# A change to a kernel

A Trainium2 kernel in raw Bass. Each change is traced through the code before it is run; then its result is given, and at the end why.

## The inputs

From the reference program:

~~~python
kernel_name = 'mk_decoder_postln_d1_seqx_r4_e0d5b6'
~~~

The reference program's inputs, by name, type and shape:

~~~text
x: float32 [2, 1024, 256]
ctx_1024: float32 [2, 77, 256]
mask_BxSxS2_ik1: int32 [2, 1024, 77]
L0_attn_Wq: float32 [256, 256]
L0_attn_Wk: float32 [256, 256]
L0_attn_Wv: float32 [256, 256]
L0_xattn_Wq: float32 [256, 256]
L0_xattn_bq: float32 [256]
L0_xattn_Wk: float32 [256, 256]
L0_xattn_bk: float32 [256]
L0_xattn_Wv: float32 [256, 256]
L0_xattn_bv: float32 [256]
L0_xattn_Wo: float32 [256, 256]
L0_xattn_bo: float32 [256]
L0_ffn_Wg: float32 [256, 8]
L0_ffn_bg: float32 [8]
L0_ffn_W1: float32 [8, 256, 512]
L0_ffn_b1: float32 [8, 512]
L0_ffn_W2: float32 [8, 512, 256]
L0_ffn_b2: float32 [8, 256]
L0_ffn_gamma: float32 [256]
L0_ffn_beta: float32 [256]
~~~

## The kernel

This version passes the check below. Parts that the changes do not touch are left out, as marked.

~~~python
from contextlib import ExitStack
import concourse.bass as bass
from concourse import mybir
ALU = mybir.AluOpType
ACT = mybir.ActivationFunctionType
AX_X = mybir.AxisListType.X
F32 = mybir.dt.float32
BF16 = mybir.dt.bfloat16
I32 = mybir.dt.int32
U32 = mybir.dt.uint32
P = 128
B, S, D = 2, 1024, 256
H, HD = 16, 16
SC = 77
NE, F = 8, 512
NT = B * S // P
C2 = D // P
TG = B * S // 512
GH = 4
NG = H // GH
NGRP = B * NG
KT = S // P
UNITS = 2 * NGRP
STEPS = KT * GH
VW = 32
PR = 8
EPS = 1e-5
INV4 = 0.25
MASKED = -4.0e9
NO_CAP = 3.0e38
SR = 4
FAR = 3
# ... lines 33 to 38 stand in the diff
    _s = 0
    while _s < SC:
        _r = _h * SC + _s
        _n = min(SC - _s, P - _r % P)
        V_RUNS.append((_h, _s, _n, _r // P, _r % P))
        _s += _n
MAXROW = 96
KROWS = 98
AHEAD = 8
AHEAD0 = 3
Q_BLOCKS = ((0, 0, 3), (48, 0, 2), (80, 0, 1))
K_BLOCKS = ((0, 0, 3), (48, 1, 2), (80, 2, 1))
EC = 17
MASK_STEPS = 9
SOON = 14
LATE = 6
LOADS = len(Q_BLOCKS) + len(K_BLOCKS)
FC = F // P
HT = NT // 2
HB = (2 * S + NE * (P - 1)) // P
XROWS = HB * P
FILLS = 4
XB, YB = 8, 6
XW = D + 2
RING = 4
LEAD = 6
FREE = 320
def build(nc, t):
    with ExitStack() as ctx:
        def sb(name, shape, dt=F32):
            return ctx.enter_context(nc.sbuf_tensor(name, shape, dt))
        def sem(name):
            return ctx.enter_context(nc.semaphore(name))
        bank = [ctx.enter_context(nc.psum_tensor(f"bank{i}", [P, 512], F32)) for i in range(4, 8)]
        quad = ctx.enter_context(nc.psum_tensor("quad", [P, 4, 512], F32))
        bank = [quad[:, i, :] for i in range(4)] + [b[:, :] for b in bank]
        scratch = {w: nc.dram_tensor(f"{w}_parts", (2 * B, 3, HD, 2 * GH * S), BF16, kind="Internal").ap()
                   for w in "qk"}
        w1d = nc.dram_tensor("w1_split", (P, 2 * C2 * FC, NE, P), BF16, kind="Internal").ap()
        w2d = nc.dram_tensor("w2_split", (P, FC, NE, 2 * D), BF16, kind="Internal").ap()
        xs = [nc.dram_tensor(f"x_sorted{h}", (XROWS, XW), F32, kind="Internal").ap() for h in range(2)]
        ys = [nc.dram_tensor(f"y_tokens{h}", (2 * S, D), F32, kind="Internal").ap() for h in range(2)]
        ident = sb("ident", [P, P])
        ident16 = sb("ident16", [P, P], BF16)
        block8 = sb("block8", [P, 8])
        iota = sb("iota", [P, HB])
        slots = sb("slots", [P, NT])
        before = sb("before", [P, P])
        before16 = sb("before16", [P, P], BF16)
        ones16 = sb("ones16", [P, P], BF16)
        wqkv = sb("wqkv", [P, 3, C2, D])
        w_in = {n: wqkv[:, i, :, :] for i, n in enumerate(("wq", "wk", "wv"))}
        w_in.update({n: sb(n, [P, C2, D]) for n in ("cwq", "cwk", "cwv", "cwo")})
# ... lines 92 to 102 left out
        ctxT = context.enter_context(nc.sbuf_tensor("ctxT", [P, C2, B * SC], F32))
        k2T = context.enter_context(nc.sbuf_tensor("k2T", [P, 2, B * SC], F32))
        v2 = context.enter_context(nc.sbuf_tensor("v2", [SC, B, D], F32))
# ... lines 106 to 126 left out
        kbd = sb("kbd", [P, B, 2, 8, SC])
        vbd = sb("vbd", [P, B, 2, VC, P])
        xbeta = [kbd[:, :, :, :, :].rearrange("p b h e s -> p (b h e s)"), vbd[:, :, :, :, :].rearrange("p b h c q -> p (b h c q)")]
        xbeta = [v[:, 0:HT * D].rearrange("p (n d) -> p n d", d=D) for v in xbeta]
        cap = sb("cap", [P, NT, SC])
        maski = cap[:, :, :].bitcast(I32)
        power = sb("power", [P, NT])
        rows = {n: sb(f"{n}_row", [P, D]) for n in ("cbv", "cbo", "gamma", "beta")}
        cbq, cbk = sb("cbq", [P, 2]), sb("cbk", [P, 2])
# ... lines 136 to 175 left out
        q2T = sb2("q2T", [P, 2, 512])
        sc2 = sb2("sc2", [P, SR, H, SC])
# ... lines 178 to 180 left out
        pT = sb2("pT", [P, 2, VC, 512])
# ... lines 182 to 194 left out
        loaded = {n: sem(n) for n in ("const_loaded", "soon_loaded", "late_loaded")}
        w_loaded = [sem(f"w_loaded{i}") for i in range(3)]
        xT_loaded = [sem(f"xT_loaded{i}") for i in range(TG)]
        qk_ready, hi_done, rest_done, mid_done, parts_done, low_done = map(sem, ("qk_ready", "hi_done", "rest_done", "mid_done", "parts_done", "low_done"))
        parts_stored = [sem(f"parts_stored{i}") for i in range(RING)]
        v_ready, v_done, v_zeroed = sem("v_ready"), sem("v_done"), sem("v_zeroed")
        ones_set = sem("ones_set")
        stack_loaded = [sem(f"stack_loaded{i}") for i in range(2)]
        max_ready, max_taken = sem("max_ready"), sem("max_taken")
        neg_hi, neg_parts, neg_turned, neg_rows = map(sem, ("neg_hi", "neg_parts", "neg_turned", "neg_rows"))
        neg_loaded = sem("neg_loaded")
        scores_ready, probs_ready, probs_used = map(sem, ("scores_ready", "probs_ready", "probs_used"))
        o_copied, o_turned, o_recip, o_normed = map(sem, ("o_copied", "o_turned", "o_recip", "o_normed"))
        out_stored = sem("out_stored")
        mask_step = sem("mask_step")
        cross_ready, k2_done, v2_done = sem("cross_ready"), sem("k2_done"), sem("v2_done")
        chain, root_wanted, root_done = map(sem, ("chain", "root_wanted", "root_done"))
        last_shifted, last_divided = sem("last_shifted"), sem("last_divided")
        x1_done, x1_turned, x1T_done, x1b_done = map(sem, ("x1_done", "x1_turned", "x1T_done", "x1b_done"))
        v2_placed, v2_zeroed = sem("v2_placed"), sem("v2_zeroed")
        q2_ready, q2_done = sem("q2_ready"), sem("q2_done")
        s2_ready, s2_taken, s2_max, s2_shifted, p2_exp = map(sem, ("s2_ready", "s2_taken", "s2_max", "s2_shifted", "p2_exp"))
        s2_summed, s2_recip, p2_done, p2_turned, pT_done = map(sem, ("s2_summed", "s2_recip", "p2_done", "p2_turned", "pT_done"))
        o2_ready, o2T_done = sem("o2_ready"), sem("o2T_done")
        y2_ready, y2_done = sem("y2_ready"), sem("y2_done")
        x2_done, x2_turned, x2T_done, xrow_done, xlow_done = map(sem, ("x2_done", "x2_turned", "x2T_done", "xrow_done", "xlow_done"))
        logits_ready, gap_done, gap_exp, stat_done, mom_done = map(sem, ("logits_ready", "gap_done", "gap_exp", "stat_done", "mom_done"))
        pool_chain, xb_done = sem("pool_chain"), sem("xb_done")
        last_done = sem("last_done")
        logits_taken, constants_set, constants_done = sem("logits_taken"), sem("constants_set"), sem("constants_done")
        w_fetched = [sem("w1_fetched"), sem("w2_fetched")]
        out_done = sem("out_done")
        w_split, w_loaded_all, b2_loaded = map(sem, ("w_split", "w_loaded_all", "b2_loaded"))
        w_stored = [sem("w1_stored"), sem("w2_stored")]
        zeros_set = sem("zeros_set")
        filled, scattered = [sem(f"filled{h}") for h in range(2)], [sem(f"scattered{h}") for h in range(2)]
        chosen_done, ranks_ready, ranks_taken, row_done, start_done, tab_done = map(sem, ("chosen_done", "ranks_ready", "ranks_taken", "row_done", "start_done", "tab_done"))
        xb_loaded = [sem(f"xb_loaded{i}") for i in range(XB)]
        xb_turned, xbT_done = sem("xb_turned"), sem("xbT_done")
        h_ready, hid_done, hh_done, hl_done = map(sem, ("h_ready", "hid_done", "hh_done", "hl_done"))
        y_ready, y_begun, y_done = sem("y_ready"), sem("y_begun"), sem("y_done")
        ys_stored = [sem(f"ys_stored{i}") for i in range(YB)]
        yg_loaded = [sem(f"yg_loaded{i}") for i in range(HT // 2)]
        dest_done = sem("dest_done")
        mixed, normed = sem("mixed"), sem("normed")
        tile_loaded = [sem(f"tile_loaded{n}") for n in range(HT)]
        y_weighted, first_scaled, first_done = map(sem, ("y_weighted", "first_scaled", "first_done"))
        block = ctx.enter_context(nc.Block())
        ORDER = [(0, 0), (1, 0), (0, 1), (1, 1), (0, 2), (0, 3), (1, 2), (1, 3)]
        X1_BANK, Q2_BANK = [0, 6, 6, 6], [2, 6, 6, 6]
        START2 = (2, 3, 5)
        LOGITS = [bank[i][:, c:c + 4 * NE] for i, c in ((2, FREE), (2, FREE), (2, 0), (3, 0))]
        RANKS = [bank[3][:, c:c + (HT + 1) * NE].rearrange("p (n e) -> p n e", e=NE) for c in (FREE, 128)]
        Y_BANK = (6, 7)
        SCORED = (9, 13)
        X2_BANK = (6, 6, 0)
        BLOCKS = 2 * HB
        MIX = (HB + 5, HB + 12)
        FETCHED = HB + 9
        SPREAD1 = [5 + j // 2 if j < HT else 1 + j for j in range(2 * HT)]
        JOBS = [(g, w, half) for b in range(B) for half in range(2) for g in (2 * b, 2 * b + 1) for w in (0, 1)]
        QK_JOBS, V_JOBS, EARLY_JOBS = 4 * TG, 2 * TG, 8
        QK_BANK = [(4, 5, 0, 1)[n % 4] if n < EARLY_JOBS else 7 for n in range(QK_JOBS)]
        def job_of(u):
            n = EARLY_JOBS - 1 + u
            return n if EARLY_JOBS <= n < QK_JOBS else None
        V_BANK = [6 + m % 2 for m in range(V_JOBS)]
        def unit_slot(k):
            return (k // 2) % 2
        def await_outputs(eng, h):
            for i in range(YB):
                eng.wait_ge(ys_stored[i], 16 * len(range(i, (h + 1) * HB, YB)))
        def load_outputs(eng, h, i):
            src = ys[h][4 * P * i:4 * P * (i + 1), :].rearrange("(n p j) d -> p n (j d)", n=2, j=2)
            eng.dma_start(yg[:, 2 * i:2 * i + 2, :, :].rearrange("p n j d -> p n (j d)"), src).then_inc(yg_loaded[i], 16)
        def load_tile(eng, n):
            src = ys[1][2 * P * n:2 * P * (n + 1), :].rearrange("(p j) d -> p (j d)", j=2)
            eng.dma_start(yg[:, n, :, :].rearrange("p j d -> p (j d)"), src).then_inc(tile_loaded[n], 16)
        @block.sync
        def _(sp):
            sp.dma_start(w_in["wq"][:, :, :], t["wqT"].rearrange("(c p) n -> p c n", p=P)).then_inc(w_loaded[0], 16)
            def load_input(g):
                sp.dma_start(xT[:, :, g * 512:(g + 1) * 512],
                             t["xT"].rearrange("(c p) n -> p c n", p=P)[:, :, g * 512:(g + 1) * 512]).then_inc(xT_loaded[g], 16)
            for g in range(2):
                load_input(g)
                if g == 0:
                    for i, n in enumerate(("wk", "wv")):
                        sp.dma_start(w_in[n][:, :, :], t[n + "T"].rearrange("(c p) n -> p c n", p=P)).then_inc(w_loaded[i + 1], 16)
                    sp.dma_start(ident[:, :], t["ident"]).then_inc(loaded["const_loaded"], 16)
            def load_late():
                late = [(w_in[n][:, :, :], t[n].rearrange("(c p) n -> p c n", p=P)) for n in ("cwq", "cwo")]
                late += [(before[:, :], t["before"]), (b1[:, :, :], t["b1"].rearrange("e (c p) -> p e c", p=P)),
                         (maski, t["mask"].rearrange("(n p) s -> p n s", p=P)),
                         (xres[:, :, :], t["x"].rearrange("(n p) d -> p n d", p=P))]
                assert len(late) == LATE
                with nc.allow_non_contiguous_dma(reason="the small bias of the experts goes over the partitions"):
                    for dst, src in late:
                        sp.dma_start(dst, src).then_inc(loaded["late_loaded"], 16)
            def store_parts(n):
                g, w, half = JOBS[n]
                b, name = g // 2, "qk"[w]
                layout = {"q": "d (h j s) -> h j d s", "k": "d (j h s) -> h j d s"}[name]
                for part in range(3):
                    if part == 0:
                        sp.wait_ge(hi_done, n + 1)
                    elif part == 1:
                        sp.wait_ge(mid_done, n + 1)
                    elif n < 4:
# ... lines 304 to 309 left out
            def load_group(pair, slot):
                for i in range(RING):
                    sp.wait_ge(parts_stored[i], 48 * (pair + 1))
                for row, part, n in Q_BLOCKS:
                    src = scratch["q"][pair:pair + 1, part:part + n, :, :].rearrange("o r d (h g s) -> g (o r d) h s", h=2, g=2)[slot]
                    sp.dma_start(qstack[slot][row:row + n * HD, :, :, :].rearrange("p h j s -> p h (j s)"), src).then_inc(stack_loaded[slot], 16)
                for row, part, n in K_BLOCKS if pair + slot else ():
                    src = scratch["k"][pair:pair + 1, part:part + n, :, :].rearrange("o r d (g s) -> g (o r d) s", g=2)[slot]
                    sp.dma_start(kstack[slot][row:row + n * HD, :, :].rearrange("p j s -> p (j s)"), src).then_inc(stack_loaded[slot], 16)
# ... lines 319 to 336 left out
            for h, s0, n, c, row in V_RUNS:
                sp.dma_start(vbd[row:row + n, :, :, c, h * HD:(h + 1) * HD].rearrange("p b h d -> p (b h) d"),
                             v2[s0:s0 + n, :, :].rearrange("p b (h d) -> p (b h) d", h=2)[:, :, h * HD:(h + 1) * HD]).then_inc(v2_placed, 16)
# ... lines 340 to 396 left out
        def _(pe):
            def project(n, c):
                g, w, half = JOBS[n]
                if c == 0:
# ... lines 401 to 403 left out
                    elif 4 <= n < EARLY_JOBS:
                        pe.wait_ge(rest_done, n - 3)
                mm = pe.matmul(bank[QK_BANK[n]], w_in[("wq", "wk")[w]][:, c, half * P:half * P + P], xT[:, c, g * 512:g * 512 + 512],
                               start=(c == 0), stop=(c == C2 - 1))
                if c == C2 - 1:
                    mm.then_inc(qk_ready, 1)
            def project_v(m, steps):
                g, pair = m // 2, m % 2
                if steps[0] == 0:
# ... lines 413 to 419 left out
                    elif m == 5:
                        pe.wait_ge(v2_done, 1)
                for step in steps:
                    i, c = step // C2, step % C2
                    tok = g * 512 + (2 * pair + i) * P
                    mm = pe.matmul(bank[V_BANK[m]][:, i * D:(i + 1) * D], xT[:, c, tok:tok + P], w_in["wv"][:, c, :],
                                   start=(c == 0), stop=(c == C2 - 1))
                if step == 3:
                    mm.then_inc(v_ready, 1)
            def project_k2(half):
# ... lines 430 to 432 left out
                for c in range(C2):
                    mm = pe.matmul(bank[6][:, half * B * SC:(half + 1) * B * SC], w_in["cwk"][:, c, half * P:half * P + P], ctxT[:, c, :],
                                   start=(c == 0), stop=(c == C2 - 1))
                if half:
                    mm.then_inc(cross_ready, 1)
            def project_v2(b):
                for c in range(C2):
                    mm = pe.matmul(bank[7][0:SC, b * D:(b + 1) * D], ctxT[:, c, b * SC:(b + 1) * SC], w_in["cwv"][:, c, :],
                                   start=(c == 0), stop=(c == C2 - 1))
                if b == B - 1:
                    mm.then_inc(cross_ready, 1)
            def max_pair(u, k, p, halves=(0, 1)):
# ... lines 445 to 448 left out
                for e in halves:
                    mm = pe.matmul(bank[2 * (p % 2) + e], q, kstack[slot][0:MAXROW, j, e * 512:e * 512 + 512],
                                   start=True, stop=True)
                if e == 1:
                    mm.then_inc(max_ready, 1)
# ... lines 454 to 462 left out
            def scores(u, k, i):
                slot, half, kt, j = unit_slot(k), k % 2, i // 4, i % 4
                pe.wait_ge(probs_ready, u * STEPS + i + 1)
                mm = pe.matmul(bank[4 + i % 2], kstack[slot][0:KROWS, j, kt * P:kt * P + P],
                               qstack[slot][0:KROWS, half, j, :], start=True, stop=True)
                mm.then_inc(scores_ready, 1)
                return mm
            def values(u, k, i):
                kt, j = i // 4, i % 4
                pe.wait_ge(probs_ready, u * STEPS + i + 3)
                pe.matmul(bank[6][32 * j:32 * j + VW, :], v_all[:, u // 2, kt, j, :], probs[:, i % PR, :],
                          start=(kt == 0), stop=(kt == KT - 1), skip_group_check=True).then_inc(probs_used, 1)
            for n in range(4):
                for c in range(C2):
                    project(n, c)
            for m in range(4):
                for c in range(C2):
                    project(4 + m, c)
                project_v(m, range(4))
            pe.wait_ge(rest_done, EARLY_JOBS)
            pe.wait_ge(ones_set, 3)
            pe.wait_ge(stack_loaded[0], 16 * LOADS)
            values_left = [(m, step) for m in range(4, V_JOBS) for step in range(4)]
            for p in range(16):
                max_pair(0, 0, p)
                if p in (1, 2):
                    project_k2(p - 1)
                elif p in (3, 4):
                    project_v2(p - 3)
                for m, step in values_left[:2 if 6 <= p < 12 else 1 if p >= 12 else 0]:
                    project_v(m, (step,))
                    values_left.remove((m, step))
            assert not values_left
            max_pair(1, 1, 0)
            turn_negmax(0, 0, first=True)
            for p in range(1, AHEAD0):
                max_pair(1, 1, p)
            pe.wait_ge(neg_loaded, 32)
            for i in range(3):
                scores(0, 0, i)
            def turn_x1(g):
                pe.wait_ge(x1_done, g * 4 + 4)
                if g == 0:
                    pe.wait_ge(loaded["late_loaded"], 16 * LATE)
                    pe.wait_ge(max_taken, UNITS * 16 + 2)
                elif g == 1:
                    pe.wait_ge(o_normed, UNITS + 1)
                elif g > 1:
                    pe.wait_ge(y2_done, g * 4 - 4)
                for c in range(C2):
                    for i in range(4):
                        tr = pe.transpose(bank[X1_BANK[g] + c][:, i * P:i * P + P], x1[:, i, c * P:c * P + P], ident[:, :])
                    tr.then_inc(x1_turned, 1)
            def project_q2(g, half):
                if half == 0:
                    pe.wait_ge(x1T_done, g * 2 + 2)
                for c in range(C2):
                    mm = pe.matmul(bank[Q2_BANK[g] + half], w_in["cwq"][:, c, half * P:half * P + P], x1T[:, c, :], start=(c == 0), stop=(c == C2 - 1))
# ... lines 521 to 541 stand in the diff
                if n < NT - 2:
                    pe.wait_ge(p2_done, n + 1)
                else:
                    pe.wait_ge(last_divided, n - NT + 3)
                for j, chunks in enumerate(TURNS):
                    m = 3 * n + j
                    if m >= 2:
                        pe.wait_ge(pT_done, m - 1)
                    for k, (half, c) in enumerate(chunks):
                        flat = sc2[:, n % SR, half * HALF:(half + 1) * HALF, :].rearrange("p h s -> p (h s)")
                        tr = pe.transpose(bank[4 + m % 2][0:VROWS[c], k * P:k * P + P], flat[:, c * P:c * P + VROWS[c]], ident[:, :])
# ... lines 553 to 558 stand in the diff
                    pe.wait_ge(q2_done, min(2 * g + 4, 2 * TG))
# ... lines 560 to 568 stand in the diff
                pe.wait_ge(o2T_done, g * 2 + 2)
                for i in range(4):
                    for c in range(C2):
                        mm = pe.matmul(bank[6 + i // 2][:, (i % 2) * D:(i % 2 + 1) * D], o2T[:, c, i * P:i * P + P], w_in["cwo"][:, c, :],
                                       start=(c == 0), stop=(c == C2 - 1))
                    mm.then_inc(y2_ready, 1)
            def turn_x2(g):
                pe.wait_ge(x2_done, g * 4 + 4)
                pe.wait_ge(q2_done, min(2 * g + 6, 2 * TG))
                if g == TG - 2:
                    pe.wait_ge(s2_taken, NT)
                for c in range(C2):
                    for i in range(4):
                        tr = pe.transpose(bank[X2_BANK[g] + c][:, i * P:i * P + P], xres[:, 4 * g + i, c * P:c * P + P], ident[:, :])
                    tr.then_inc(x2_turned, 1)
            def turn_last(c):
                if c == 0:
                    pe.wait_ge(x2_done, NT)
                    pe.wait_ge(tab_done, 1)
                    pe.wait_ge(s2_taken, NT)
                else:
                    pe.wait_ge(x2T_done, 2 * TG - 1)
                for i in range(4):
                    tr = pe.transpose(bank[3][:, i * P:i * P + P], xres[:, NT - 4 + i, c * P:c * P + P], ident[:, :])
                tr.then_inc(x2_turned, 1)
            def logits2(g):
                pe.wait_ge(x2T_done, 2 * g + 2)
                if g == TG - 2:
                    pe.wait_ge(s2_taken, NT)
                elif g:
                    pe.wait_ge(logits_taken, g)
                for i in range(4):
                    for c in range(C2):
                        mm = pe.matmul(LOGITS[g][:, i * NE:(i + 1) * NE], x2T[:, c, i * P:(i + 1) * P], wg[:, c, :],
                                       start=(c == 0), stop=(c == C2 - 1))
                mm.then_inc(logits_ready, 1)
            def rank(g):
                h = g // 2
                pe.wait_ge(chosen_done, g + 1)
                if h:
                    pe.wait_ge(logits_taken, TG)
                if g == 0:
                    pe.wait_ge(constants_done, 2)
                for i in range(4):
                    n = 4 * (g % 2) + i
                    pe.matmul(RANKS[h][:, n, :], before16[:, :], chosen[:, 4 * g + i, :], start=(n == 0), stop=True, skip_group_check=True)
                    later = chosen[:, 4 * g + i:4 * g + i + 1, :].to_broadcast([P, HT - n, NE])
                    mm = pe.matmul(RANKS[h][:, n + 1:HT + 1, :], ones16[:, :], later, start=(n == 0), stop=True, skip_group_check=True)
                mm.then_inc(ranks_ready, 1)
# ... lines 618 to 630 left out
            def unit(it, k, last):
                u = it * 4 + k
                def ahead(i):
                    if i < STEPS:
                        scores(u, k, i)
                    elif not (last and k == 3):
# ... lines 637 to 646 left out
                def heads(m):
# ... lines 648 to 651 left out
                for m in range(KT):
# ... lines 653 to 656 left out
                    if m:
                        heads(m - 1)
                    halves = [(p, e) for p in (when if u else when0)[m] for e in range(2)]
                    for i, n in enumerate(SPREAD if len(halves) < 6 else (2, 2, 2)):
                        ahead(4 * m + 3 + i)
                        for p, e in halves[:n]:
                            pair(*p, halves=(e,))
                        halves = halves[n:]
                    if m == 0 and u:
                        turn_out(u - 1)
                    if m in (2, 3) and job_of(u) is not None:
                        if m == 2:
                            pe.wait_ge(o_normed, u + 1)
                        project(job_of(u), m - 2)
                    if last and k == 3:
                        if m == 0:
                            turn_x1(0)
                        elif m == 1:
                            for half in range(2):
                                project_q2(0, half)
                            pe.wait_ge(mask_step, MASK_STEPS)
                        elif m in START2:
                            for half in range(2):
                                scores2(START2.index(m), half)
                heads(KT - 1)
                if not (last and k + 2 > 3):
                    max_pair(u + 2, k + 2, AHEAD - 1)
                ahead(STEPS + 2)
            for it in range(3):
                for k in range(4):
                    unit(it, k, False)
            for k in range(4):
                unit(3, k, True)
            turn_out(UNITS - 1)
            pe.wait_ge(v2_placed, 16 * len(V_RUNS))
            for n in range(NT):
                g, i = n // 4, n % 4
                def next_scores(half):
                    if n + FAR < NT:
                        scores2(n + FAR, half)
                if i == 1 and g < TG - 1:
                    turn_probs(n, lambda k: [project_q2(g + 1, half) for half in range(2)] if k == 0 else None)
                    for half in range(2):
                        next_scores(half)
                elif i == 3 and g < TG - 1:
                    turn_probs(n, lambda k: None)
                else:
                    turn_probs(n, next_scores)
                if i == 0 and g < TG - 1:
                    turn_x1(g + 1)
                if i == 1 and 0 < g < TG - 1:
                    turn_x2(g - 1)
                if i == 3 and g < TG - 1:
                    values2(g, 0)
                    if n == NT - 5:
# ... lines 712 to 719 stand in the diff
                    for half in range(2):
                        values2(g, half, slice((i - 1) * P, (i + 1) * P))
            turn_x2(TG - 2)
            logits2(TG - 2)
            def turn_block(m):
                pe.wait_ge(xb_loaded[m % XB], 16 * (m // XB) + 16)
                if m < 2:
                    pe.wait_ge(pT_done, 3 * NT - 1 + m)
                for c in range(4):
                    tr = pe.transpose(bank[4 + m % 2].bitcast(BF16)[:, c * P:(c + 1) * P], xb[:, m % XB, c * P:(c + 1) * P], ident16[:, :])
                tr.then_inc(xb_turned, 1)
            def load_start(m):
                h, i = m // HB, m % HB
                if i == 0:
                    pe.wait_ge(start_done, h + 1)
                return pe.value_load(start_of[0:1, h, i:i + 1], min_val=0, max_val=(NE - 1) * P)
            def start_hidden(m):
                if m == 0:
                    pe.wait_ge(w_loaded_all, 16 * len(w_all))
                    pe.wait_ge(s2_taken, NT)
                pe.wait_ge(xbT_done, m + 1)
                if m < 3:
                    pe.wait_ge(logits_taken, max(m + 1, 2))
            def hidden(m, at, steps):
                terms = [(half, part, c) for c in range(C2) for half, part in ((0, 0), (0, 1), (1, 0))]
                for step in steps:
                    fc, k = step // len(terms), step % len(terms)
                    half, part, c = terms[k]
                    mm = pe.matmul(bank[m % 3][:, fc * P:(fc + 1) * P], w1[half][c][fc][:, bass.ds(at, P)],
                                   xbT[:, m % 3, 2 * part + c, :], start=(k == 0), stop=(k == len(terms) - 1))
                    if step == HSTEPS - 1:
                        mm.then_inc(h_ready, 1)
            def start_output(m):
                pe.wait_ge(hl_done, m + 1)
                if m >= 2:
                    pe.wait_ge(y_done, m - 1)
                else:
                    pe.wait_ge(y2_done, NT)
            def output(m, at, step):
                fc, a = step // 2, (hh, hl)[step % 2]
                n = 2 * D if a is hh else D
                mm = pe.matmul(bank[Y_BANK[m % 2]][:, 0:n], a[:, m % 2, fc, :], w2[fc][:, bass.ds(at * (2 * D // P), n)],
                               start=(step == 0), stop=(fc == FC - 1), skip_group_check=True)
                if step == YSTEPS - 1:
                    mm.then_inc(y_ready, 1)
            HSTEPS, YSTEPS, ALONE = 6 * FC, 2 * FC, 6
            turn_block(0)
            turn_block(1)
# ... lines 768 to 774 left out
            for m in range(BLOCKS):
# ... lines 776 to 790 left out
                elif m == 2:
                    logits2(TG - 1)
                elif m == 4:
# ... lines 794 to 796 left out
        def _(dve):
# ... lines 798 to 835 left out
            for p in range(16):
                reduce_max(0, 0, p)
                if p == 6:
                    dve.wait_ge(cross_ready, 2)
                    dve.tensor_tensor(v2[:, :, :], bank[7][0:SC, :].rearrange("p (b d) -> p b d", b=B),
                                      rows["cbv"][0:SC, :].rearrange("p (o d) -> p o d", o=1).to_broadcast([SC, B, D]), ALU.add).then_inc(v2_done, 1)
# ... lines 842 to 899 left out
            def take(n, between=None):
# ... lines 901 to 903 left out
                dve.tensor_tensor(sc2[:, n % SR, :, :].rearrange("p (e h) s -> p e h s", e=4),
                                  quad[:, :, 0:4 * SC].rearrange("p e (h s) -> p e h s", s=SC),
                                  cap[:, n:n + 1, :].rearrange("p o (u s) -> p o u s", u=1).to_broadcast([P, 4, 4, SC]),
# ... lines 907 to 916 left out
            def over_heads(v):
                return v.rearrange("p (h o) -> p h o", o=1).to_broadcast([P, H, SC])
# ... lines 919 to 942 left out
            def top_two(g):
                tiles = slice(4 * g, 4 * g + 4)
                dve.wait_ge(logits_ready, g + 1)
                dve.tensor_tensor(logits[:, tiles, :], LOGITS[g].rearrange("p (n e) -> p n e", e=NE),
                                  bg[:, :].rearrange("p (o e) -> p o e", o=1).to_broadcast([P, 4, NE]), ALU.add).then_inc(logits_taken, 1)
                dve.wait_ge(logits_taken, g + 1)
# ... lines 949 to 962 left out
            def place(h):
                tiles = slice(HT * h, HT * h + HT)
# ... lines 965 to 967 left out
                dve.tensor_copy(ranked[:, :, :], RANKS[h]).then_inc(ranks_taken, 1)
                dve.wait_ge(ranks_taken, h + 1)
# ... lines 970 to 988 left out
            def weigh(h):
                tiles = slice(HT * h, HT * h + HT)
# ... lines 991 to 1034 left out
            def normalise(u):
                sums = bank[7].rearrange("p (q j c) -> p q j c", q=4, c=VW)
                dve.wait_ge(o_turned, u + 2)
                dve.reciprocal(rden[:, :].rearrange("p (q j) -> p q j", q=4), sums[:, :, :, HD]).then_inc(o_recip, 1)
                dve.wait_ge(o_recip, u + 1)
                inv = rden[:, :].rearrange("p (q j o) -> p q j o", q=4, o=1).to_broadcast([P, 4, GH, HD])
                dst = attn[:, u // 4, u % 4, :, :].rearrange("p q (j d) -> p q j d", d=HD)
                dve.tensor_tensor(dst, sums[:, :, :, 0:HD], inv, ALU.mult).then_inc(o_normed, 1)
            def unit(it, k, last):
# ... lines 1044 to 1057 left out
                elif not (last and k == 3):
                    for p in range(AHEAD):
# ... lines 1060 to 1062 left out
                        elif p == 2 and job is not None:
                            split_mid(job)
                        elif p == 3 and job is not None:
# ... lines 1066 to 1089 left out
            for n in range(NT):
# ... lines 1091 to 1103 left out
                elif i == 3 and g < TG - 1 or i == 0 and 0 < g < TG - 1:
# ... lines 1105 to 1118 left out
                if n + FAR in SCORED:
                    top_two(SCORED.index(n + FAR))
                if i == 0 and 0 < g < TG - 1:
                    take(n + FAR, lambda: root_moments(4 * g - 4, 4 * g))
                elif n + FAR < NT:
                    take(n + FAR)
                if n + FAR == NT - 1:
# ... lines 1126 to 1138 left out
            def group_stats(k, g):
# ... lines 1140 to 1142 left out
                dve.wait_ge(stat_done, 4 * ORDER.index((k, g)) + 4)
# ... lines 1144 to 1163 left out
            for m in range(BLOCKS):
# ... lines 1165 to 1172 left out
                elif m == 1:
                    low_x2(TG - 2)
                elif m == 2:
                    low_x2(TG - 1)
                elif m == 3:
                    top_two(TG - 1)
                elif m == 5:
                    place(1)
                elif m == 7:
                    weigh(1)
                for g in range(2):
                    if m == MIX[g]:
                        mix(g, 0)
                    elif m == MIX[g] + 1:
                        mix(g, 1)
                    elif m == MIX[g] + 2:
                        group_stats(0, g)
                    elif m == MIX[g] + 3:
                        centre(g)
                    elif m == MIX[g] + 4:
                        first_norm(g)
                    elif m == MIX[g] + 5:
                        group_stats(1, g)
                    elif m == MIX[g] + 6:
                        last_moments(g)
            def mix_weighted(g):
                tiles, own = slice(4 * g, 4 * g + 4), slice(4 * (g % 2), 4 * (g % 2) + 4)
# ... lines 1200 to 1206 left out
            def times_gamma(g):
                tiles = slice(4 * g, 4 * g + 4)
                dve.wait_ge(first_done, 4 * (g - 1))
                link(dve.tensor_tensor(acc[:, tiles, :], acc[:, tiles, :], rows["gamma"][:, :].rearrange("p (o d) -> p o d", o=1).to_broadcast([P, 4, D]), ALU.mult))
            def plus_beta(g):
                tiles, own = slice(4 * g, 4 * g + 4), slice(4 * (g % 2), 4 * (g % 2) + 4)
# ... lines 1213 to 1230 left out
        def _(act):
# ... lines 1232 to 1236 left out
            def keep_values(m):
                act.wait_ge(v_ready, m + 1)
                g, pair = m // 2, m % 2
                for i in range(2):
                    tile = 4 * g + 2 * pair + i
                    b, kt = tile // KT, tile % KT
                    cp = act.activation(v_all[:, b * NG:(b + 1) * NG, kt, :, 0:HD],
                                        bank[V_BANK[m]][:, i * D:(i + 1) * D].rearrange("p (g j d) -> p g j d", g=NG, d=HD), ACT.Copy)
                cp.then_inc(v_done, 1)
            soon = [(w_in[n][:, :, :], t[n].rearrange("(c p) n -> p c n", p=P)) for n in ("cwk", "cwv")]
            soon += [(ctxT[:, :, :], t["ctxT"].rearrange("(c p) n -> p c n", p=P)),
                     (block8[:, :], t["block8"]), (iota[:, :], t["iota"]), (slots[:, :], t["slots"]),
                     (cbq[:, :], t["cbq"].rearrange("(h p) -> p h", p=P)), (cbk[:, :], t["cbk"].rearrange("(h p) -> p h", p=P)),
                     (wg[:, :, :], t["wg"].rearrange("(c p) n -> p c n", p=P)),
                     (bg[:, :], t["bg"].rearrange("(o n) -> o n", o=1).to_broadcast([P, NE]))]
            soon += [(rows[n][:, :], t[n].rearrange("(o n) -> o n", o=1).to_broadcast([P, D])) for n in ("cbv", "cbo", "gamma", "beta")]
# ... lines 1253 to 1257 left out
            act.activation(credit[:, 6:7], v_all[:, 0, 0, 0, HD:HD + 1], ACT.Exp)
            for n in range(4):
                high(n)
            for m in range(4):
                high(4 + m)
                keep_values(m)
                if m == 1:
                    for i in range(RING):
                        act.wait_ge(parts_stored[i], 48)
                    for row, part, n in K_BLOCKS:
                        src = scratch["k"][0:1, part:part + n, :, :].rearrange("o r d (g s) -> g (o r d) s", g=2)[0]
                        act.dma_start(kstack[0][row:row + n * HD, :, :].rearrange("p j s -> p (j s)"), src).then_inc(stack_loaded[0], 16)
            act.wait_ge(cross_ready, 1)
            for half in range(2):
                cp = act.activation(k2T[:, half, :], bank[6][:, half * B * SC:(half + 1) * B * SC], ACT.Identity, bias=cbk[:, half:half + 1])
# ... lines 1273 to 1286 left out
            def keep_turned(n):
# ... lines 1288 to 1290 left out
                for j, chunks in enumerate(TURNS):
# ... lines 1292 to 1295 left out
                    (half, c), k = chunks[0], len(chunks)
                    rows_ = VROWS[c]
                    dst = pT[0:rows_, half, c:c + k, i * P:i * P + P] if j < 2 else pT[0:rows_, :, c, i * P:i * P + P]
                    act.activation(dst, bank[4 + m % 2][0:rows_, 0:k * P].rearrange("p (k q) -> p k q", q=P), ACT.Copy).then_inc(pT_done, 1)
# ... lines 1300 to 1305 left out
            def keep_q2(g):
                for half in range(2):
# ... lines 1308 to 1310 left out
                    act.activation(q2T[:, half, :], bank[Q2_BANK[g] + half], ACT.Identity, bias=cbq[:, half:half + 1]).then_inc(q2_done, 1)
# ... lines 1312 to 1333 left out
            def unit(it, k, last):
                u = it * 4 + k
                for i in range(2, STEPS):
# ... lines 1337 to 1339 left out
                    if last and k == 3:
                        if i == 5:
                            keep_x1T(0)
                        elif i == 9:
                            keep_q2(0)
                        elif i == 4 * START2[1] + 5:
                            exp2(0)
                        elif i == 4 * START2[2] + 5:
# ... lines 1348 to 1361 left out
            for n in range(NT):
# ... lines 1363 to 1368 left out
                if n + FAR - 1 < NT:
                    exp2(n + FAR - 1)
# ... lines 1371 to 1407 left out
            for m in range(BLOCKS):
# ... lines 1409 to 1414 left out
                elif m == 6:
# ... lines 1416 to 1436 left out
        def _(pool):
            pool.memset(v_all[:, :, :, :, HD:HD + 1], 1.0).then_inc(v_zeroed, 1)
            pool.wait_ge(v_zeroed, 1)
            pool.memset(v_all[:, :, :, :, HD + 1:VW], 0.0).then_inc(v_zeroed, 1)
# ... lines 1441 to 1454 left out
            for i, (s_, k_) in enumerate(((o_copied, 1), (o_turned, 1), (o_normed, 1))):
# ... lines 1456 to 1469 left out
            step(pool.memset(vbd[:, :, :, :, :], 0.0))
# ... lines 1471 to 1477 left out
            for b in range(B):
                for half in range(2):
                    step(pool.tensor_tensor(kbd[:, b, half, :, :],
                                            k2T[:, half, b * SC:(b + 1) * SC].rearrange("p (o s) -> p o s", o=1).to_broadcast([P, 8, SC]),
                                            block8[:, :].rearrange("p (h o) -> p h o", o=1).to_broadcast([P, 8, SC]), ALU.mult))
# ... lines 1483 to 1522 left out
            def add_bias2(n):
                pool.wait_ge(x1_done, n // 4 * 4 + 4)
                pool.tensor_tensor(xres[:, n, :], x1[:, n % 4, :], rows["cbo"][:, :], ALU.add).then_inc(x1b_done, 1)
# ... lines 1526 to 1530 left out
            def over_heads(v):
                return v.rearrange("p (h o) -> p h o", o=1).to_broadcast([P, H, SC])
# ... lines 1533 to 1548 left out
            for n in range(NT - 3):
# ... lines 1550 to 1553 left out
                elif i == 3 or i == 0 and 0 < g < TG - 1:
                    divide(n + 1)
                if n == NT - 5:
                    divide(n + 2)
                    for j in range(2):
                        scatter(0, j)
                elif n == NT - 4:
                    for j in range(2):
                        scatter(1, j)
                if i == 0 and g:
                    root(2 + g, 4 * g - 4, 4 * g)
                if n + FAR < NT - 1:
                    shift(n + FAR)
                if i in (1, 2) and g < TG - 1:
                    add_bias2(4 * g + 2 + 2 * i)
                    add_bias2(4 * g + 3 + 2 * i)
                if n == 2:
                    root(2, KT, NT)
            for k in range(2, HT):
                for j in range(2):
                    scatter(k, j)
            def send_block(m):
                h = m // HB
                pool.wait_ge(y_done, m + 1)
                pool.indirect_dma_start(ys[h], bass.IndirectOffsetOnAxis(ap=dest[:, m % XB:m % XB + 1], axis=0), ysb[:, m % YB, :], None, bounds_check=2 * S - 1, oob_is_err=False).then_inc(ys_stored[m % YB], 16)
            def add_beta(g):
                pool.wait_ge(x2_done, 4 * g + 4)
                pool.wait_ge(s2_ready, NT)
                pool.wait_ge(o2_ready, 2 * TG)
                own = slice(4 * (g % 2), 4 * (g % 2) + 4)
                pool.tensor_tensor(xbeta[g // 2][:, own, :], xres[:, 4 * g:4 * g + 4, :],
                                   rows["beta"][:, :].rearrange("p (o d) -> p o d", o=1).to_broadcast([P, 4, D]), ALU.add).then_inc(xb_done, 1)
            root(6, NT - 4, NT)
            for m in range(BLOCKS):
                send_block(m)
                for j, at in enumerate(SPREAD1):
                    if at == m:
                        pool.wait_ge(h_ready, m + 4)
                        scatter(HT + j // 2, j % 2)
                if m in (HB - 3, HB - 1, HB + 1, HB + 3):
                    add_beta((m - (HB - 3)) // 2)
                for g in range(2):
                    for k, at in enumerate((MIX[g], MIX[g] + 3)):
                        if m == at + 1:
                            root(7 + ORDER.index((k, g)), 4 * g, 4 * g + 4)
            for k, g in ORDER[4:]:
                root(7 + ORDER.index((k, g)), 4 * g, 4 * g + 4)
def kernel(**inputs):
    import numpy as np
    import concourse.bacc as bacc
    from concourse.bass_utils import run_bass_kernel_spmd as run
# ... lines 1605 to 1614 stand in the diff
        "wqT": np.ascontiguousarray(np.asarray(inputs["L0_attn_Wq"]).T),
        "wkT": np.ascontiguousarray(np.asarray(inputs["L0_attn_Wk"]).T),
        "wvT": np.ascontiguousarray(np.asarray(inputs["L0_attn_Wv"]).T),
        "ident": np.eye(P, dtype=np.float32),
        "block8": np.repeat(np.eye(8, dtype=np.float32), HD, axis=0),
        "iota": np.tile(np.arange(HB, dtype=np.float32), (P, 1)),
        "slots": np.arange(NT * P, dtype=np.float32).reshape(NT, P).T % S * 2,
        "before": np.triu(np.ones((P, P), np.float32), 1),
    }
    nc = bacc.Bacc("TRN2", target_bir_lowering=False, num_devices=1)
    t = {n: nc.dram_tensor(f"in_{n}", a.shape, mybir.dt.from_np(a.dtype), kind="ExternalInput").ap() for n, a in arrays.items()}
    t["out"] = nc.dram_tensor("out_y", (B * S, D), F32, kind="ExternalOutput").ap()
    build(nc, t)
    r = run(nc, [{f"in_{n}": a for n, a in arrays.items()}], core_ids=[0])
    return r.results[0]["out_y"].reshape(B, S, D)
~~~

## The check

Each version is built for the chip and then run in the instruction-level simulator with its race detector on. The run must end, and the outputs must be finite and agree with the reference within bounds. A version can fail by a data race, a semaphore race, a deadlock, NaN or inf, wrong values, a read of memory that it has not written, or a refusal by the build. The simulator fills memory that was never written with NaN and refuses most reads of bytes that still belong to an earlier tile.

## Change 1, to the kernel above

~~~diff
--- before.py
+++ after.py
@@ -33,6 +33,7 @@
 HALF = H // 2
 VC = -(-HALF * SC // P)
 VROWS = [min(P, HALF * SC - c * P) for c in range(VC)]
+PAIR_CHUNKS = [(2 * j * SC // P, ((2 * j + 2) * SC - 1) // P) for j in range(HALF // 2)]
 TURNS = [[(h, c) for c in range(VC - 1)] for h in range(2)] + [[(h, VC - 1) for h in range(2)]]
 V_RUNS = []
 for _h in range(HALF):
@@ -521,21 +522,20 @@
                 mm.then_inc(q2_ready, 1)
             def scores2(n, half):
                 g, i = n // 4, n % 4
-                if i == 0:
-                    pe.wait_ge(q2_done, g * 2 + half + 1)
                 if half == 0:
+                    if i == 0:
+                        pe.wait_ge(q2_done, g * 2 + 2)
                     if n:
                         pe.wait_ge(s2_taken, n)
                     if n in SCORED:
-                        logits2(SCORED.index(n))
-                elif n in SCORED:
-                    pe.wait_ge(logits_taken, SCORED.index(n) + 1)
-                if n == NT - 2 and half == 1:
-                    pe.wait_ge(ranks_taken, 1)
-                for e in (2 * half, 2 * half + 1):
-                    mm = pe.matmul(bank[e][:, 0:4 * SC], q2T[:, half, i * P:i * P + P],
-                                   kbd[:, g // 2, half, 4 * (e % 2):4 * (e % 2) + 4, :].rearrange("p h s -> p (h s)"),
-                                   start=True, stop=True)
+                        pe.wait_ge(logits_taken, SCORED.index(n) + 1)
+                    if n == NT - 2:
+                        pe.wait_ge(ranks_taken, 1)
+                for e in range(4):
+                    rows_ = slice(2 * HD * e, 2 * HD * e + 2 * HD)
+                    mm = pe.matmul(bank[e][:, 2 * SC * half:2 * SC * half + 2 * SC], q2T[rows_, half, i * P:i * P + P],
+                                   kbd[rows_, g // 2, half, 2 * e:2 * e + 2, :].rearrange("p h s -> p (h s)"),
+                                   start=True, stop=True, skip_group_check=True)
                 if half == 1:
                     mm.then_inc(s2_ready, 1)
             def turn_probs(n, between):
@@ -553,6 +553,8 @@
                     tr.then_inc(p2_turned, 1)
                     if j:
                         between(j - 1)
+                    elif n + FAR in SCORED:
+                        logits2(SCORED.index(n + FAR))
             def values2(g, half, queries=slice(0, 4 * P)):
                 if half == 0:
                     pe.wait_ge(pT_done, 12 * g + 3 * (queries.stop // P))
@@ -560,9 +562,11 @@
                     if g:
                         pe.wait_ge(y2_done, 4 * g)
                         pe.wait_ge(x2T_done, min(2 * g, 2 * TG - 4))
-                for c in range(VC):
-                    mm = pe.matmul(bank[6 + half][:, queries], vbd[0:VROWS[c], g // 2, half, c, :], pT[0:VROWS[c], half, c, queries],
-                                   start=(c == 0), stop=(c == VC - 1))
+                for k in range(2):
+                    for j, chunks in enumerate(PAIR_CHUNKS):
+                        c, out_rows = chunks[k], slice(2 * HD * j, 2 * HD * j + 2 * HD)
+                        mm = pe.matmul(bank[6 + half][out_rows, queries], vbd[0:VROWS[c], g // 2, half, c, out_rows], pT[0:VROWS[c], half, c, queries],
+                                       start=(k == 0), stop=(k == 1), skip_group_check=True)
                 if queries.stop == 4 * P:
                     mm.then_inc(o2_ready, 1)
             def project_o2(g):
@@ -712,8 +716,11 @@
                         pe.wait_ge(s2_taken, NT - 2)
                         rank(0)
                         rank(1)
-                    next_scores(0)
-                    values2(g, 1)
+                        values2(g, 1)
+                        next_scores(0)
+                    else:
+                        next_scores(0)
+                        values2(g, 1)
                     next_scores(1)
                     project_o2(g)
                 elif n in (NT - 3, NT - 1):
@@ -1605,10 +1612,11 @@
     x = np.ascontiguousarray(inputs["x"]).reshape(B * S, D)
     def a(name):
         return np.ascontiguousarray(inputs[name])
+    heads = np.concatenate([np.arange(HD) + HD * (4 * e + 2 * half + k) for half in range(2) for e in range(4) for k in range(2)])
     arrays = {
         "ctxT": np.ascontiguousarray(a("ctx_1024").reshape(B * SC, D).T), "mask": a("mask_BxSxS2_ik1").reshape(B * S, SC),
-        "cwq": a("L0_xattn_Wq"), "cwk": a("L0_xattn_Wk"), "cwv": a("L0_xattn_Wv"), "cwo": a("L0_xattn_Wo"),
-        "cbq": a("L0_xattn_bq"), "cbk": a("L0_xattn_bk"), "cbv": a("L0_xattn_bv"), "cbo": a("L0_xattn_bo"),
+        "cwq": np.ascontiguousarray(a("L0_xattn_Wq")[:, heads]), "cwk": np.ascontiguousarray(a("L0_xattn_Wk")[:, heads]), "cwv": a("L0_xattn_Wv"), "cwo": a("L0_xattn_Wo"),
+        "cbq": np.ascontiguousarray(a("L0_xattn_bq")[heads]), "cbk": np.ascontiguousarray(a("L0_xattn_bk")[heads]), "cbv": a("L0_xattn_bv"), "cbo": a("L0_xattn_bo"),
         "wg": a("L0_ffn_Wg"), "bg": a("L0_ffn_bg"), "w1": a("L0_ffn_W1"), "b1": a("L0_ffn_b1"),
         "w2": a("L0_ffn_W2"), "b2": a("L0_ffn_b2"), "gamma": a("L0_ffn_gamma"), "beta": a("L0_ffn_beta"),
         "x": x, "xT": np.ascontiguousarray(x.T),
~~~

### Trace

1. The diff, hunk by hunk.
   - `PAIR_CHUNKS` is a new constant derived from SC=77.
   - `scores2` changes from two K=128 matmuls per half, in banks 2·half and 2·half+1, to four K=32 matmuls in banks 0 to 3. Its waits on `q2_done`, `logits_taken` and `ranks_taken` move into half 0, and `logits2` leaves it.
   - `turn_probs` gains `logits2(SCORED.index(n + FAR))` after its first chunk (bank 2).
   - `values2` writes bank 6+half in 32-row strips, two chunks per strip.
   - At n=NT-5=11, `values2(g, 1)` goes before `next_scores(0)`.
   - On the host, the columns of cwq and cwk and the entries of cbq and cbk are permuted by `heads`.

2. `PAIR_CHUNKS`: HALF=8 and VC=ceil(616/128)=5, with VROWS 128,128,128,128,104. Pair j covers rows 154j to 154j+153. That gives 0..153 → (0,1), 154..307 → (1,2), 308..461 → (2,3) and 462..615 → (3,4). Every pair spans exactly two different chunks, so `chunks[k]` for k=0,1 misses no row and repeats none.

3. Is the head order consistent? `heads` runs over half, then e, then k, and picks original head 4e+2·half+k. In half `half`, position 2e+k sits on partitions 32e+16k onward. `kbd` is `k2T` times `block8`, so on rows 32e..32e+31 only head indices 2e and 2e+1 are nonzero. These are exactly the `2 * e:2 * e + 2` that is read.
   - The product lands in bank e at column 154·half+77k. `take` reads `quad[:, :, 0:4 * SC]` as "p e (h s)" into `(e h)`, so the slot is 4e+(2·half+k), the original head.
   - For half=1, e=3, k=1 the slot is 15 and the host head is 12+2+1=15.
   - The values side (cwv, cwo, vbd, pT) stays in natural order, as do cbv and cbo. cbq and cbk carry the same permutation as their weights. The order closes.

4. Are the K=32 operands legal? `q2T[rows_, half, ...]` and `kbd[rows_, ...]` both start at partitions 0, 32, 64, 96. The Trainium skill (TensorE, row and column tiling) admits row tiles at those four starts. Output is 128 partitions by 154 fp32, ending at column 308 of 512, within one bank.

5. Do row tiles meet in a bank? The Trainium skill (PSUM) says that two TensorE writes from different row tiles of one tiling mode into one bank × quadrant collide. Row tile e writes only bank e in both halves, so the concurrent tiles have disjoint banks. The half-1 `start=True` clears bits in bank e, not data, and half 0's result is already a complete single-matmul group. `s2_ready` is on the last matmul (half 1, e=3); matmuls complete in program order even when packed, so the one increment covers all eight.

6. The early use of banks 2 and 3 in half 0. For g=0 those are `Q2_BANK[0]`=2, read by `keep_q2(0)` until `q2_done` reaches 2. The new wait `g * 2 + 2` is 2 before any score is written. Banks 0 and 1 held x1 turned, and `project_q2` already waited for `x1T_done` 2. For n≥1 `s2_taken` ≥ n covers all four banks before half 0. This closes.

7. `values2` accumulation. For k=0 the strips j=0..3 each use `start=True`, clearing bits only in quadrant j of bank 6+half. For k=1 they add to their own quadrant. Output rows 32j and M=32 make four column tiles with disjoint partitions. Column tiles may share a bank.
   - K is 128, or 104 for c=4, from partition 0. `vbd[..., c, out_rows]` is zero outside the pair's rows, as the memset and V_RUNS make it, so dropped chunks contribute nothing.
   - In the last group the second query slice clears bits again, but earlier columns are finished data. `o2_ready` is on j=3, k=1, last in order.

8. The `logits_taken` wait in half 0: can it lock? At n=6, `turn_probs(6, next_scores)` issues chunk 0, `logits2(0)`, chunk 1, then `scores2(9, 0)`, which waits for `logits_taken` 1. The vector queue runs `top_two(0)` in its iteration 6, before `take(9)`, and that needs `logits_ready` 1, already queued. The pass through chunk 2 is not needed by printed lines. At n=10 `logits2(1)` needs `logits_taken` 1, given long before.

9. `logits2(0)` itself waits for `x2T_done` 2, one chunk sooner than before. The transposes for it are in `turn_x2(0)` at the end of iteration 5, so PE has issued them. The scalar lines that place the copies are left out; a copy placed after chunk 1 of `keep_turned(6)` would lock, but no printed line puts it there.

10. Does `logits2(0)` strike bank 2 while `take(8)` reads it? Formerly it followed `pe.wait_ge(s2_taken, n)` with n=9. Now it follows `turn_probs(6)` chunk 0, with `p2_done` 7, `pT_done` 17 and `x2T_done` 2. Columns 320..351 are disjoint from 0..307, but the Trainium skill (PSUM) counts the same bank and quadrant as a collision.
   - `scores2(8)` was issued in iteration 5, before `turn_x2(0)`. Its reader `take(8)` is in vector iteration 5.
   - `p2_done` 7 is `divide(6)`, which need not follow `take(8)`. The chain through `x2_done` ≥ 4, `turn_x2(0)` and the scalar copies to `x2T_done` 2 covers it if x2 is finished after `take(8)`, or if the copies follow `exp2(8)`. Those lines are left out. This is the weak point: open, neither proved nor refuted.
   - The same question stands at n=10 for `take(12)`.

11. n=11: `rank(0)` and `rank(1)` write bank 3 after `s2_taken` 14. Then `values2(g, 1)` goes first and `scores2(14, 0)` waits for `ranks_taken` 1. `place(0)` must precede `take(14)` on the vector queue even in the old order, since half 1 of the same tile held that wait. It needs only `ranks_ready`. The reorder leaves bank 7's work free of the wait. `values2(2, 0)` with its waits still precedes.

12. Weighing. Indices, head order, accumulation bits and tile positions all close. The riskiest access is `logits2` in bank 2 without the explicit `s2_taken` wait. Its cover can come only through the remaining waits, such as `pe.wait_ge(x2T_done, 2 * g + 2)`, and the left-out producer lines. No printed line shows the race, and no certain fault stands. The forecast is a pass, with a bank conflict in step 10 as the main doubt.

Verdict before the run: it passes the check (chance of passing: 56 in 100).

### Result

The version failed with a data race.

~~~text
PsumBankConflict: PSUM bank conflict (core 0): PE WRITE(quad) and the earlier DVE READ(quad) both use PSUM bank 6, partitions 0-31, and nothing orders them: the earlier instruction is DVE instruction #502 and engine PE is only synchronized with DVE instructions through #499.
Prior Instruction I-9719 : DVE TensorTensor wait:S[p2_turned]>=15 out=[dt.float32@sc2_set:[[4928, 128], [1, 1232]]] in=[dt.float32@quad_set:[[2048, 128], [512, 4], [1, 308]], dt.float32@cap_set+616:[[1232, 128], [0, 4], [0, 4], [1, 77]]] op=AluOpType.min  update:S[s2_taken]++1
Current Instruction I-3911 :  PE Matmult wait:S[x2T_done]>=2 out=[dt.float32@quad_set+1344:[[2048, 128], [1, 8]]] in=[dt.float32@wg_set:[[16, 128], [1, 8]], dt.float32@wqkv_set:[[1536, 128], [1, 128]]] start_tensor_calc=True stop_tensor_calc=False tile_size=(128, 128) tile_position=(0, 0) 
~~~

## Trying a fix

Step 10 found this fault. Offset 1344 is 2·512+320, `LOGITS[0]` in `bank[2]`, which the message calls bank 6. `cap_set+616` is 8·77, so the reader, DVE #502, is `take(8)`. PE has synchronized only through #499. Both early `logits2` calls need `s2_taken` at `n + FAR`.

~~~diff
--- before.py
+++ after.py
@@ -555,4 +555,5 @@
                         between(j - 1)
                     elif n + FAR in SCORED:
+                        pe.wait_ge(s2_taken, n + FAR)
                         logits2(SCORED.index(n + FAR))
             def values2(g, half, queries=slice(0, 4 * P)):
~~~

At n=6 and n=10 the wait asks for 9 and 13, so `take(8)` and `take(12)` have finished before bank 2 is written. Their scores were issued one iteration earlier, and `take(8)` waits only for `p2_turned` 15, already queued, so a lock is unlikely. The wait comes one chunk earlier than the old one. Left-out vector and scalar lines, and a second conflict behind the first, remain the risk. Chance of passing: 85 in 100.

The patched version passed the check.

The run confirms that waiting for `s2_taken` at `n + FAR` cures the conflict in the simulator; the patched version was not run on a chip. The wait at n=10 was not tested alone. PE gives up starting `logits2` and the later chunks before `take(n + FAR - 1)` ends. The forecast's "waits only for `p2_turned` 15" is a guess: the message prints that wait, but the opening lines of `take` are left out.

## Why change 1 failed

By the Trainium skill (PSUM), a TensorE write overlapping a VectorE read in one bank and quadrant raises `PSUM_COLLISION`, even at disjoint columns, and the reader mostly gets wrong data, so a chip is at risk too. Before the change, `scores2(9, 0)` ran `pe.wait_ge(s2_taken, n)` ahead of `logits2(0)`. The latest such wait now ahead of it is that of `scores2(8, 0)`, which covers tiles 0 to 7.

The trace in hindsight. Step 10 found the exact pair and the governing bank rule, then left it "open, neither proved nor refuted". Step 12 turned that into a pass with "No printed line shows the race". An unproved cover was thereby counted as cover.

The printed code shows the guard being lost: `logits2(SCORED.index(n))` stood after `pe.wait_ge(s2_taken, n)`, and the new call `logits2(SCORED.index(n + FAR))` had no such wait. The waits that step 10 lists, `p2_done` 7, `pT_done` 17 and `x2T_done` 2, concern other tiles or group 0's transposes. None directly acknowledges that `take(8)` has finished reading `quad`, and any indirect cover rested on left-out lines.

The twin at n=10, `logits2(1)` against `take(12)`, lost the same wait. Whether it also races is not shown by the run.

To carry over. When a PSUM write by TensorE is hoisted above a semaphore wait, name the last VectorE or ScalarE access, read or write, to each bank and quadrant that it writes, and the remaining wait, direct or through a chain of other engines, that orders the write after it; if none can be named, count the pair as unordered, even at disjoint columns.
